# Start-up schedule of the attention phase: second-half q, k and relative-position steps moved earlier, constant-row copies reassigned between engines, later-needed loads deferred

A Trainium2 kernel in raw Bass, reviewed for correctness before it was run.

## The reference

~~~python
import numpy as np
import jax
import jax.numpy as jnp
def _softmax(x, axis=-1):
    return jax.nn.softmax(x, axis=axis)
def _gelu(x):
    return jax.nn.gelu(x, approximate=True)
def _silu(x):
    return jax.nn.silu(x)
def _sigmoid(x):
    return jax.nn.sigmoid(x)
def _layernorm(x, axis=-1, eps=1e-05):
    m = jnp.mean(x, axis=axis, keepdims=True)
    v = jnp.var(x, axis=axis, keepdims=True)
    return (x - m) / jnp.sqrt(v + eps)
def _scatter_add(tgt, idx, src, axis=0):
    return tgt.at[idx].add(src)
def _segment_sum(src, seg, n):
    return jax.ops.segment_sum(src, seg, n)
kernel_name = 'mk_conv_seq_d2_conv_nhwc768_r4_d220d0'
def setup_inputs(seed: int=0):
    np.random.seed(seed)
    _w = jnp.asarray
    def _rec_inputs():
        import jax
        import jax.numpy as jnp
        _gk = jax.random.key(seed)
        x = -0.0004039 + 1 * jax.random.normal(jax.random.fold_in(_gk, 1), (4, 16, 16, 192), jnp.float32)
        return x
    x = _rec_inputs()
    def _L0_conv_setup():
        import jax, jax.numpy as jnp
        import numpy as np
        B, H, W, C = (4, 16, 16, 192)
        NH = 12
        HD = C // NH
        WS = 14
        MLP = 768
        SCALE = HD ** (-0.5)
        EPS = 1e-06
        def _layernorm(x, g, b):
            m = jnp.mean(x, axis=-1, keepdims=True)
            v = jnp.var(x, axis=-1, keepdims=True)
            return (x - m) * jax.lax.rsqrt(v + EPS) * g + b
        key = jax.random.key(seed)
        ks = jax.random.split(key, 8)
        p = lambda k, shape: jax.random.normal(k, shape, jnp.float32) * 0.02
        return {'x': jax.random.normal(ks[0], (B, H, W, C), jnp.float32), 'ln1_g': jnp.ones((C,), jnp.float32), 'ln1_b': jnp.zeros((C,), jnp.float32), 'qkv_w': p(ks[1], (C, 3 * C)), 'qkv_b': jnp.zeros((3 * C,), jnp.float32), 'proj_w': p(ks[2], (C, C)), 'proj_b': jnp.zeros((C,), jnp.float32), 'rel_pos_h': p(ks[3], (2 * WS - 1, HD)), 'rel_pos_w': p(ks[4], (2 * WS - 1, HD)), 'ln2_g': jnp.ones((C,), jnp.float32), 'ln2_b': jnp.zeros((C,), jnp.float32), 'fc1_w': p(ks[5], (C, MLP)), 'fc1_b': jnp.zeros((MLP,), jnp.float32), 'fc2_w': p(ks[6], (MLP, C)), 'fc2_b': jnp.zeros((C,), jnp.float32)}
    _L0_conv_all = _L0_conv_setup()
    _L0_conv_in = {k: v for k, v in _L0_conv_all.items() if k in ('ln1_g', 'ln1_b', 'qkv_w', 'qkv_b', 'proj_w', 'proj_b', 'rel_pos_h', 'rel_pos_w', 'ln2_g', 'ln2_b', 'fc1_w', 'fc1_b', 'fc2_w', 'fc2_b')}
    del _L0_conv_all
    def _L1_conv_setup():
        import jax, jax.numpy as jnp
        import numpy as np
        def _dht(x):
            f = jnp.fft.fftn(x)
            return f.real + f.imag
        key = jax.random.key(seed)
        ks = jax.random.split(key, 5)
        B, H, W, C = (2, 32, 64, 192)
        nb, fac = (8, 1)
        bs = C // nb
        scale = 0.02
        x = jax.random.normal(ks[0], (B, H, W, C), dtype=jnp.float32)
        w1 = scale * jax.random.normal(ks[1], (2, nb, bs, bs * fac), dtype=jnp.float32)
        b1 = scale * jax.random.normal(ks[2], (2, nb, bs * fac), dtype=jnp.float32)
        w2 = scale * jax.random.normal(ks[3], (2, nb, bs * fac, bs), dtype=jnp.float32)
        b2 = scale * jax.random.normal(ks[4], (2, nb, bs), dtype=jnp.float32)
        return {'x': x, 'w1': w1, 'b1': b1, 'w2': w2, 'b2': b2}
    _L1_conv_all = _L1_conv_setup()
    _L1_conv_in = {k: v for k, v in _L1_conv_all.items() if k in ('w1', 'b1', 'w2', 'b2')}
    del _L1_conv_all
    return {'x': x, 'L0_conv_ln1_g': _L0_conv_in['ln1_g'], 'L0_conv_ln1_b': _L0_conv_in['ln1_b'], 'L0_conv_qkv_w': _L0_conv_in['qkv_w'], 'L0_conv_qkv_b': _L0_conv_in['qkv_b'], 'L0_conv_proj_w': _L0_conv_in['proj_w'], 'L0_conv_proj_b': _L0_conv_in['proj_b'], 'L0_conv_rel_pos_h': _L0_conv_in['rel_pos_h'], 'L0_conv_rel_pos_w': _L0_conv_in['rel_pos_w'], 'L0_conv_ln2_g': _L0_conv_in['ln2_g'], 'L0_conv_ln2_b': _L0_conv_in['ln2_b'], 'L0_conv_fc1_w': _L0_conv_in['fc1_w'], 'L0_conv_fc1_b': _L0_conv_in['fc1_b'], 'L0_conv_fc2_w': _L0_conv_in['fc2_w'], 'L0_conv_fc2_b': _L0_conv_in['fc2_b'], 'L1_conv_w1': _L1_conv_in['w1'], 'L1_conv_b1': _L1_conv_in['b1'], 'L1_conv_w2': _L1_conv_in['w2'], 'L1_conv_b2': _L1_conv_in['b2']}
def reference(x, L0_conv_ln1_g, L0_conv_ln1_b, L0_conv_qkv_w, L0_conv_qkv_b, L0_conv_proj_w, L0_conv_proj_b, L0_conv_rel_pos_h, L0_conv_rel_pos_w, L0_conv_ln2_g, L0_conv_ln2_b, L0_conv_fc1_w, L0_conv_fc1_b, L0_conv_fc2_w, L0_conv_fc2_b, L1_conv_w1, L1_conv_b1, L1_conv_w2, L1_conv_b2):
    import jax
    import jax.numpy as jnp
    def _L0_conv_ref(x, ln1_g, ln1_b, qkv_w, qkv_b, proj_w, proj_b, rel_pos_h, rel_pos_w, ln2_g, ln2_b, fc1_w, fc1_b, fc2_w, fc2_b):
        import jax, jax.numpy as jnp
        import numpy as np
        B, H, W, C = (4, 16, 16, 192)
        NH = 12
        HD = C // NH
        WS = 14
        MLP = 768
        SCALE = HD ** (-0.5)
        EPS = 1e-06
        def _layernorm(x, g, b):
            m = jnp.mean(x, axis=-1, keepdims=True)
            v = jnp.var(x, axis=-1, keepdims=True)
            return (x - m) * jax.lax.rsqrt(v + EPS) * g + b
        shortcut = x
        h = _layernorm(x, ln1_g, ln1_b)
        pad_h = -H % WS
        pad_w = -W % WS
        Hp, Wp = (H + pad_h, W + pad_w)
        nwh, nww = (Hp // WS, Wp // WS)
        h = jnp.pad(h, ((0, 0), (0, pad_h), (0, pad_w), (0, 0)))
        xw = h.reshape(B, nwh, WS, nww, WS, C).transpose(0, 1, 3, 2, 4, 5)
        xw = xw.reshape(-1, WS * WS, C)
        Bw = B * nwh * nww
        N = WS * WS
        qkv = xw @ qkv_w + qkv_b
        qkv = qkv.reshape(Bw, N, 3, NH, HD).transpose(2, 0, 3, 1, 4)
        qkv = qkv.reshape(3, Bw * NH, N, HD)
        q, k, v = (qkv[0], qkv[1], qkv[2])
        coords = jnp.arange(WS)[:, None] - jnp.arange(WS)[None, :] + (WS - 1)
        Rh = rel_pos_h[coords]
        Rw = rel_pos_w[coords]
        rq = q.reshape(Bw * NH, WS, WS, HD)
        rel_h = jnp.einsum('bhwc,hkc->bhwk', rq, Rh)
        rel_w = jnp.einsum('bhwc,wkc->bhwk', rq, Rw)
        bias = (rel_h[:, :, :, :, None] + rel_w[:, :, :, None, :]).reshape(Bw * NH, N, N)
        scores = jnp.einsum('bqd,bkd->bqk', q, k) * SCALE + bias
        attn = jax.nn.softmax(scores, axis=-1)
        o = jnp.einsum('bqk,bkd->bqd', attn, v)
        o = o.reshape(Bw, NH, WS, WS, HD).transpose(0, 2, 3, 1, 4).reshape(Bw, WS, WS, C)
        o = o @ proj_w + proj_b
        o = o.reshape(B, nwh, nww, WS, WS, C).transpose(0, 1, 3, 2, 4, 5)
        o = o.reshape(B, Hp, Wp, C)[:, :H, :W, :]
        x1 = shortcut + o
        m = _layernorm(x1, ln2_g, ln2_b)
        m = jax.nn.gelu(m @ fc1_w + fc1_b, approximate=False)
        out = x1 + m @ fc2_w + fc2_b
        return out
    def _L1_conv_ref(x, w1, b1, w2, b2):
        import jax, jax.numpy as jnp
        import numpy as np
        def _dht(x):
            f = jnp.fft.fftn(x)
            return f.real + f.imag
        SPARSITY = 0.01
        FRAC = 1.0
        bias = x
        B, H, W, C = x.shape
        nb = w1.shape[1]
        bs = C // nb
        xf = x.astype(jnp.float32)
        X_k = _dht(xf).reshape(B, H, W, nb, bs)
        X_nk = jnp.roll(jnp.flip(xf, axis=(1, 2)), shift=(1, 1), axis=(1, 2)).reshape(B, H, W, nb, bs)
        total = H // 2 + 1
        kept = int(total * FRAC)
        r0, r1 = (total - kept, min(total + kept, H))
        a = X_k[:, r0:r1, :kept]
        an = X_nk[:, r0:r1, :kept]
        ein = lambda t, w: jnp.einsum('bhwni,nio->bhwno', t, w)
        o1_k = jax.nn.relu(0.5 * (ein(a, w1[0]) - ein(an, w1[1]) + ein(a, w1[1]) + ein(an, w1[0])) + b1[0])
        o1_nk = jax.nn.relu(0.5 * (ein(an, w1[0]) - ein(a, w1[1]) + ein(an, w1[1]) + ein(a, w1[0])) + b1[1])
        o2_k = 0.5 * (ein(o1_k, w2[0]) - ein(o1_nk, w2[1]) + ein(o1_k, w2[1]) + ein(o1_nk, w2[0])) + b2[0]
        o2_nk = 0.5 * (ein(o1_nk, w2[0]) - ein(o2_k, w2[1]) + ein(o1_nk, w2[1]) + ein(o2_k, w2[0])) + b2[1]
        s = o2_k + o2_nk
        s = jnp.sign(s) * jnp.maximum(jnp.abs(s) - SPARSITY, 0.0)
        full = jnp.zeros((B, H, W, nb, bs), jnp.float32).at[:, r0:r1, :kept].set(s)
        full = full.reshape(B, H, W, C)
        out = _dht(full) / full.size
        return out.astype(x.dtype) + bias
    def _gn(v, G=32, eps=1e-05):
        B_, H_, W_, C_ = v.shape
        g = v.reshape(B_, H_, W_, G, C_ // G)
        m = jnp.mean(g, axis=(1, 2, 4), keepdims=True)
        s = jnp.var(g, axis=(1, 2, 4), keepdims=True)
        return ((g - m) / jnp.sqrt(s + eps)).reshape(v.shape)
    def _ln_c(v, eps=1e-06):
        m = jnp.mean(v, axis=-1, keepdims=True)
        s = jnp.var(v, axis=-1, keepdims=True)
        return (v - m) / jnp.sqrt(s + eps)
    def _ln_t(v, eps=1e-05):
        m = jnp.mean(v, axis=-1, keepdims=True)
        s = jnp.var(v, axis=-1, keepdims=True)
        return (v - m) / jnp.sqrt(s + eps)
    def _to_tokens(v):
        B_, H_, W_, C_ = v.shape
        return v.reshape(B_, H_ * W_, C_)
    def _from_tokens(t, like):
        return t.reshape(like.shape)
    x = _L0_conv_ref(x, L0_conv_ln1_g, L0_conv_ln1_b, L0_conv_qkv_w, L0_conv_qkv_b, L0_conv_proj_w, L0_conv_proj_b, L0_conv_rel_pos_h, L0_conv_rel_pos_w, L0_conv_ln2_g, L0_conv_ln2_b, L0_conv_fc1_w, L0_conv_fc1_b, L0_conv_fc2_w, L0_conv_fc2_b)
    x = _L1_conv_ref(x, L1_conv_w1, L1_conv_b1, L1_conv_w2, L1_conv_b2)
    return x
_drawn_inputs = setup_inputs
def setup_inputs(seed=0):
    import zlib
    import numpy as np
    out = dict(_drawn_inputs(seed))
    spreads = {'L0_conv_ln1_g': (1.0, 0.6),
     'L0_conv_ln1_b': (0.0, 0.8),
     'L0_conv_qkv_b': (0.0, 0.283),
     'L0_conv_proj_b': (0.0, 0.1),
     'L0_conv_ln2_g': (1.0, 0.6),
     'L0_conv_ln2_b': (0.0, 0.8),
     'L0_conv_fc1_b': (0.0, 0.285),
     'L0_conv_fc2_b': (0.0, 0.1)}
    factors = {'L0_conv_qkv_w': 6.804,
     'L0_conv_rel_pos_h': 8.0,
     'L0_conv_rel_pos_w': 8.0,
     'L1_conv_w1': 8.0,
     'L1_conv_b1': 64.0,
     'L1_conv_w2': 8.0,
     'L1_conv_b2': 64.0}
    for name, (base, spread) in spreads.items():
        noise = np.random.default_rng([zlib.crc32(name.encode()), seed]).standard_normal(out[name].shape)
        drawn = base * np.exp(spread * noise) if base else spread * noise
        out[name] = jnp.asarray(drawn.astype(out[name].dtype))
    for name, factor in factors.items():
        out[name] = (out[name] * factor).astype(out[name].dtype)
    return out
~~~

## The kernel before

This version passed the check below.

Parts that the change does not touch are left out, as marked.

~~~python
from contextlib import ExitStack
import concourse.bass as bass
from concourse import mybir
import numpy as np
F32 = mybir.dt.float32
F32R = mybir.dt.float32r
ALU = mybir.AluOpType
ACT = mybir.ActivationFunctionType
AX = mybir.AxisListType
B, H, W, C = 4, 16, 16, 192
NH, HD, WS = 12, 16, 14
MLP = 768
EPS = 1e-6
CF = C // 2
NT = B * H * W // 128
HH = NH // 2
WIN = WS * WS
HWIN = WIN // 2
GC = B * WIN
QB, QR, QN = GC, GC + 128, GC + 256
PADB = (WS - 2) * WS
PADR = WS * (WS - 2) + (WS - 2) * 2
KB, KPB = GC, GC + 112
KR = KPB + PADB
KPR = KR + 128
KN = KPR + PADR
BIG = 1e30
NB = 8
BS = C // NB
SHRINK = 0.01
NW = 9
CAS = C + 1
# ... lines 33 to 165 left out
def build(nc, a):
    place = bank_order()
    ctx = ExitStack()
    with ctx:
        def sb(name, shape, dt=F32):
            return ctx.enter_context(nc.sbuf_tensor(name, shape, dt))
        def sem(name):
            return ctx.enter_context(nc.semaphore(name))
        bank = [ctx.enter_context(nc.psum_tensor(f"bank{i}", [128, 512], F32)) for i in range(8)]
# ... lines 175 to 205 left out
        nmr = sb("nmr", [128, NT])
        zeros = sb("zeros", [128, 128])
        wproj = sb("wproj", [CF, 2, C])
        with ExitStack() as early:
            wqkv = early.enter_context(nc.sbuf_tensor("wqkv", [CF, 2, 3 * C], F32))
            early.enter_context(nc.sbuf_tensor("beside_wqkv", [CF, 2 * MLP - 6 * C], F32))
            wf1_raw = early.enter_context(nc.sbuf_tensor("wf1_raw", [CF, 2, MLP], F32))
        wf1 = sb("wf1", [CF, 2, 2, MLP], F32R)
        wf2 = sb("wf2", [128, 6, C])
        half4 = sb("half4", [CF, NB // 2])
        w12 = sb("w12", [CF, 2, 2, 2, BS])
        b1c = sb("b1c", [CF, 2, 2])
        b20c = sb("b20c", [CF, 2])
        b2r = sb("b2r", [128, 2, C])
        NOP, NOK, OWN = 6, 6, 5
        Q_STEPS = [(0, 0), (0, 1), (0, 2)]
        K_STEPS = [(0, 3), (0, 4), (0, 5)]
        R_STEPS = [(1, 2), (1, 3), (1, 4), (1, 5)]
        W_STEPS = [(8, 3), (9, 3), (10, 3), (11, 3)]
        L_STEPS = [(NH, 5), (NH + 1, 1)]
        E_LAG = 18
        negmax = sb("negmax", [128, 2, 16])
        negmax2 = sb("negmax2", [128, 2, 2, 2, 8])
        maxt = sb("maxt", [32, 2, 128], F32R)
        def raw(t):
            return t.bitcast(F32)
        ARENA = 32512
        QF_AT = 8 * QN + 4 * QN + 4 * KN + 2 * WS * 84
        with ExitStack() as last:
            last.enter_context(nc.sbuf_tensor("ahead_of_last", [128, QF_AT], F32))
            q_last = last.enter_context(nc.sbuf_tensor("q_last", [128, QN], F32R))
            k_last = last.enter_context(nc.sbuf_tensor("k_last", [128, KN], F32R))
        arena = sb("arena", [128, ARENA])
        with ExitStack() as scores:
            qop = scores.enter_context(nc.sbuf_tensor("qop", [128, OWN, QN], F32R))
            kop = scores.enter_context(nc.sbuf_tensor("kop", [128, OWN, KN], F32R))
        with ExitStack() as mlp:
            h2t = mlp.enter_context(nc.sbuf_tensor("h2t", [CF, 2, 2, 1024], F32R))
        later = sb("later", [128, OWN * QN + OWN * KN])
        def layout(*items, at=0):
            views = []
# ... lines 247 to 284 left out
        def qo(h):
            return qop[:, h % NOP] if h % NOP < OWN else q_last[:, :]
        def ko(h):
            return kop[:, h % NOK] if h % NOK < OWN else k_last[:, :]
        xn_at = vaug_at + 11 * NH * 32
        xn = arena[:, xn_at:xn_at + NT * C].rearrange("p (t c) -> p t c", t=NT)
        qw = arena[0:CF, xn_at:xn_at + 1024]
        rows_at = xn_at + NT * C
        rows_k = arena[64:128, rows_at:rows_at + KN]
        rows_q = arena[96:128, 0:QN]
        wf1_f32, = layout((CF, (2, MLP), F32))
        x1_at = 2 * MLP + 2 * 1024
# ... lines 297 to 340 left out
        small_in = sem("small_in")
        weights_in = sem("weights_in")
        relw_in = [sem(f"relw_in{i}") for i in range(2)]
        wqkv_in = sem("wqkv_in")
        bv_in = sem("bv_in")
        rows_in = sem("rows_in")
        late_in = sem("late_in")
        wf1_in = sem("wf1_in")
        wf1_high = sem("wf1_high")
# ... lines 350 to 352 left out
        tables_in = sem("tables_in")
        qrows_set = sem("qrows_set")
        qrows_copied = sem("qrows_copied")
        krows_set = [sem(f"krows_set{i}") for i in range(NOK)]
        set_up = sem("set_up")
        zeros_set = sem("zeros_set")
# ... lines 359 to 375 left out
        k_loaded = [sem(f"k_loaded{i}") for i in range(NOK)]
        r_loaded = [sem(f"r_loaded{i}") for i in range(NOP)]
        max_found = sem("max_found")
        max_high = sem("max_high")
# ... lines 380 to 405 left out
        GROUPS = [(0, 2 * WIN), (2 * WIN, 4 * WIN), (GC, QN)]
# ... lines 407 to 432 left out
        def q_rows(h, part):
            f, j = h // HH, h % HH
            src = q2[j:j + HH * (HD - 1) + 1:HH, f, part, None, :].to_broadcast([HD, 2, QN])
            return raw(qo(h)[32 * part:32 * part + 32]), raw(src)
        block = ctx.enter_context(nc.Block())
        @block.sync
        def _(sp):
            for i in range(4):
                sp.dma_start(xt[:, 2 * i:2 * i + 2], xd[:, 2 * i:2 * i + 2]).then_inc(x_in[i], 16)
            sp.dma_start(wqkv[:], a["qkv_w_dj"].rearrange("(f p) n -> p f n", f=2)).then_inc(wqkv_in, 16)
            sp.wait_ge(x_in[3], 16)
            sp.dma_start(relw[:, 0], a["relw"][:, 0]).then_inc(relw_in[0], 16)
            sp.dma_start(rows_k, a["krows"]).then_inc(rows_in, 16)
            sp.dma_start(rows_q, a["qrows"]).then_inc(rows_in, 16)
            sp.dma_start(relw[:, 1], a["relw"][:, 1]).then_inc(relw_in[1], 16)
            sp.wait_ge(qrows_set, 1)
            src = qop[120:126, None, 0].to_broadcast([6, OWN - 1, QN])
            sp.dma_start(raw(qop[120:126, 1:OWN]), raw(src)).then_inc(qrows_copied, 16)
            for g in range(3):
                sp.wait_ge(*is_read(("q", 0, g)))
            for h in range(OWN):
                if h == 1:
                    sp.wait_ge(r_loaded[0], 16)
                for part in range(2):
                    dst, src = q_rows(h, part)
                    sp.dma_start(dst, src).then_inc(q_first[h], 16)
            sp.dma_start(wproj[:], a["proj_w"].rearrange("(f p) n -> p f n", f=2)).then_inc(weights_in, 16)
            sp.dma_start(wf2[:], a["fc2_w"].rearrange("(m p) n -> p m n", m=6)).then_inc(weights_in, 16)
            def load_maxima(h):
                sp.wait_ge(*is_read(("mx", h)))
                sp.dma_start(raw(qo(h)[126:128, 0:GC]), raw(maxt[0:16, h % 2, 0:HWIN])).then_inc(maxg_loaded[h % 2], 16)
                sp.dma_start(raw(qo(h)[126:128, QB:QN]), raw(maxt[16:32:4, h % 2])).then_inc(maxw_loaded[h % 2], 16)
            for h in range(NH):
                load_maxima(h)
                if h == 1:
                    sp.wait_ge(*is_full(("rel", 1, 1, 1)))
                    sp.dma_start(raw(k_last[64:128, :]), raw(kop[64:128, 0])).then_inc(krows_set[OWN], 16)
                    sp.dma_start(raw(q_last[120:126, :]), raw(qop[120:126, 0])).then_inc(qrows_copied, 16)
            for n in range(4):
                sp.wait_ge(*is_read(("f2", n)))
                sp.dma_start(sd[:, 2 * n:2 * n + 2], y[:, 2 * n:2 * n + 2]).then_inc(y_stored, 16)
            sp.wait_ge(y_stored, 64)
            sw = scratch.rearrange("b h w c -> (b h) w c")
            sp.dma_start(y2[0:64, :, :], sw[:, 0:8, :]).then_inc(y2_in, 16)
            sp.dma_start(y2[64:128, 0, :], sw[:, 8, :]).then_inc(y2_in, 16)
            sp.dma_start(y2[64:128, 1:8, :], sw[:, W - 1:W // 2:-1, :]).then_inc(y2_in, 16)
            od = a["out"].rearrange("b h w c -> (b h) w c")
            for n in range(4):
                sp.wait_ge(*is_read(("ic", n)))
                sp.dma_start(od[:, 2 * n:2 * n + 2, :], res[0:64, 2 * n:2 * n + 2, :]).then_inc(out_stored, 16)
            sp.wait_ge(out_stored, 16 * 9)
        @block.gpsimd
        def _(pool):
            nc.gpsimd.memset(zeros[:], 0.0).then_inc(zeros_set, 1)
            nc.gpsimd.memset(mhalf[:], -0.5).then_inc(set_up, 1)
            nc.gpsimd.memset(h1t[:, :, QB + 112:QR], 0.0).then_inc(set_up, 1)
            for f in range(2):
                nc.gpsimd.memset(raw(relc[:, f, :, :, QB + 112:QR]), 0.0).then_inc(set_up, 1)
            nc.gpsimd.memset(negmax[:], 0.0).then_inc(set_up, 1)
            pool.wait_ge(set_up, 5)
            def scales(ln, t0, n):
                nc.gpsimd.tensor_tensor(rstd[:, ln, t0:t0 + n], veps[:, ln, t0:t0 + n], mhalf[:, 0:n],
                                        ALU.pow).then_inc(rstd_done, 1)
            for i in range(4):
# ... lines 497 to 500 left out
            def halves(row):
                return row.rearrange("n o -> (n o)").rearrange("(f p) -> p f", p=CF)
            later_inputs = (
                    (pb[:], a["proj_b"].partition_broadcast(128)),
                    (f2b[:], a["fc2_b"].partition_broadcast(128)),
                    (f1b[:], a["fc1_b"].rearrange("(m p) -> p m", p=128)),
                    (ln2[:, :, 0], a["ln2_g"].rearrange("(f p) -> p f", p=CF)),
                    (ln2[:, :, 1], a["ln2_b"].rearrange("(f p) -> p f", p=CF)),
                    (half4[:], a["half4"]),
                    (b20c[:], halves(a["b2"][0])),
                    (b2r[:, 0], a["b2"][0].rearrange("n o -> (n o)").partition_broadcast(128)),
                    (b2r[:, 1], a["b2"][1].rearrange("n o -> (n o)").partition_broadcast(128)),
                    (b1c[:, 0], halves(a["b1"][0])),
                    (b1c[:, 1], halves(a["b1"][1])),
                    (w12[:, 0, 0], a["w1"][0].rearrange("(f n) i o -> (n i) f o", f=2)),
                    (w12[:, 0, 1], a["w1"][1].rearrange("(f n) i o -> (n i) f o", f=2)),
                    (w12[:, 1, 0], a["w2"][0].rearrange("(f n) i o -> (n i) f o", f=2)),
                    (w12[:, 1, 1], a["w2"][1].rearrange("(f n) i o -> (n i) f o", f=2)))
            for dst, src in later_inputs[:12]:
                pool.dma_start(dst, src, allow_slow_non_contiguous=True).then_inc(late_in, 16)
            stage_tables = ((fw, "fw"), (cas, "cas"), (fg, "fg"), (ig, "ig"), (iw14, "iw14"), (iw8, "iw8"))
            def pad_k(f):
                pool.wait_ge(*is_read(("k", f, 2)))
                for at, n in ((KPB + 16, PADB - 16), (KPR, PADR)):
                    nc.gpsimd.tensor_copy(k2[:, f, :, at:at + n],
                                          k2[:, f, :, KPB:KPB + 1].to_broadcast([CF, 2, n])).then_inc(k_padded, 1)
            def load_k(h):
                f, j = h // HH, h % HH
                if h == OWN:
                    pool.wait_ge(*is_full(("rel", 1, 1, 1)))
                if h >= NOK:
                    pool.wait_ge(*is_full(("E", h - NOK, 4)))
                    pool.wait_ge(*is_full(("E", h - NOK, 5)))
                for g in range(3):
                    pool.wait_ge(*is_read(("k", f, g)))
                pool.wait_ge(k_padded, 2 * (f + 1))
                for copy in range(2):
                    pool.dma_start(raw(ko(h)[32 * copy:32 * copy + 32]),
                                   raw(k2[j:j + HH * (HD - 1) + 1:HH, f])).then_inc(k_loaded[h % NOK], 16)
            pool.wait_ge(rows_in, 32)
            pool.wait_ge(rstd_done, 4)
            nc.gpsimd.tensor_copy(kop[64:128, 2], rows_k).then_inc(krows_set[2], 1)
            pool.wait_ge(krows_set[2], 1)
            pad_k(0)
            load_k(0)
            for f in range(2):
                for j in range(HH):
                    h = f * HH + j
                    o = h % NOP
                    if h >= OWN:
                        if h >= NOP:
                            pool.wait_ge(*is_full(("E", h - NOP, 4)))
                            pool.wait_ge(*is_full(("E", h - NOP, 5)))
                        for g in range(3):
                            pool.wait_ge(*is_read(("q", f, g)))
                        for part in range(2):
                            dst, src = q_rows(h, part)
                            pool.dma_start(dst, src).then_inc(q_loaded[o], 16)
                    for axis in range(2):
                        for p in range(2):
                            pool.wait_ge(*is_read(("rel", f, axis, p)))
                    if h == 0:
                        pool.wait_ge(qrows_set, 1)
                    pool.dma_start(raw(qo(h)[64:120]),
                                   raw(relc[j:j + HH * (WS - 1) + 1:HH, f])).then_inc(r_loaded[o], 16)
                    if h == OWN - 1:
                        for c in range(2):
                            pool.dma_start(wf1_raw[:, c], a["fc1_w"][CF * c:CF * c + CF, :]).then_inc(wf1_in, 16)
                        for dst, src in later_inputs[12:]:
                            pool.dma_start(dst, src, allow_slow_non_contiguous=True).then_inc(late_in, 16)
                    if h + 1 < NH:
                        load_k(h + 1)
                    if h < 2:
                        pool.wait_ge(k_padded, 2)
                        pool.wait_ge(krows_set[2 + h], 1)
                        nc.gpsimd.tensor_copy(kop[64:128, 3 + h], rows_k).then_inc(krows_set[3 + h], 1)
                    if h == OWN - 1:
                        pool.wait_ge(krows_set[4], 1)
                        pad_k(1)
            for i in range(NOP):
                pool.wait_ge(r_loaded[i], 16 * len(range(i, HH, NOP)))
            for h in range(NH - NOK, NH):
                pool.wait_ge(k_loaded[h % NOK], 32 * (h // NOK + 1))
            pool.wait_ge(late_in, 15 * 16)
            for c in range(2):
                pool.dma_start(wf1_f32[:, c], a["fc1_w"][CF * c:CF * c + CF, :]).then_inc(wf1_again, 16)
            for t in range(NT):
                nc.gpsimd.tensor_tensor(xt[:, t], xt[:, t], pb[:], ALU.add).then_inc(xpb_done, 1)
            nc.gpsimd.tensor_tensor(wsum[:, 0], w12[:, 1, 0], w12[:, 1, 1], ALU.add).then_inc(wsum_done, 1)
            nc.gpsimd.tensor_tensor(wsum[:, 1], w12[:, 1, 0], w12[:, 1, 1], ALU.subtract).then_inc(wsum_done, 1)
            pool.wait_ge(wsum_done, 2)
            for i in range(2):
                for x in range(2):
                    nc.gpsimd.tensor_tensor(
                        wbd[:, i, x].rearrange("p f (n o) -> p f n o", n=NB // 2),
                        (w12[:, 0, x] if i == 0 else wsum[:, x])[:, :, None].to_broadcast([CF, 2, NB // 2, BS]),
                        half4[:, None, :, None].to_broadcast([CF, 2, NB // 2, BS]), ALU.mult).then_inc(wbd_done, 1)
            pool.wait_ge(wbd_done, 4)
            nc.gpsimd.tensor_tensor(wps[:], wbd[:, 1, 0], wbd[:, 1, 1], ALU.add).then_inc(wps_done, 1)
            pool.wait_ge(*is_full(("pvw", NH // 2 - 1)))
            for dst, name in stage_tables:
                pool.dma_start(dst, a[name]).then_inc(tables_in, 16)
            nc.gpsimd.tensor_tensor(bsum, b2r[:, 0], b2r[:, 1], ALU.add).then_inc(bsum_done, 1)
            for i in range(2):
                pool.wait_ge(veps_done, 5 + i)
                scales(1, 4 * i, 4)
            for n in range(4):
                pool.wait_ge(*is_read(("pr", n)))
                for t in (2 * n, 2 * n + 1):
                    nc.gpsimd.tensor_tensor(x1b[:, t], x1[:, t], f2b[:], ALU.add).then_inc(x1b_done, 1)
        def grid_read(eng, f, bp, into):
            key = ("hT", bp, f)
            eng.wait_ge(*is_full(key))
            into(win(h1t[:, f], "G", 2 * bp, 2), nat(ps(key)[0:CF, :], "G", 2)).then_inc(h1_grid[f], 1)
        def edges_read(f, bp, into):
            key = ("hT", bp, f)
            into(win(h1t[:, f], "B", 2 * bp, 2), nat(ps(key)[0:CF, :], "B", 2))
            into(win(h1t[:, f], "R", 2 * bp, 2), nat(ps(key)[0:CF, :], "R", 2)).then_inc(emptied(key), 1)
        def outputs_read(eng, copy, f, bp):
            key = ("oT", f, bp)
            eng.wait_ge(*is_full(key))
            if bp < 2:
                ins = copy(nat(ot[:, f, 512 * bp:512 * bp + 512], "G", 2),
                           ps(key)[0:CF, 0:2 * WIN].rearrange("p (b h w) -> p b h w", b=2, h=WS))
            else:
                copy(nat(ot[:, f], "B", B), ps(key)[0:CF, 0:112].rearrange("p (b h w) -> p b h w", b=B, h=2))
                ins = copy(nat(ot[:, f], "R", B),
                           ps(key)[0:CF, 128:256].rearrange("p (b h w) -> p b h w", b=B, h=H))
            ins.then_inc(emptied(key), 1)
        def fa_places(n):
            return (lambda bank: bank[0:CF, 0:400].rearrange("p (t m) -> p t m", t=2)[:, :, 0:128]
                    .rearrange("p t (m h) -> p t m h", m=16),
                    lambda row: row.rearrange("p (m g) -> p m g", m=16)[:, :, 16 * n:16 * n + 16]
                    .rearrange("p m (t h) -> p t m h", t=2))
        def flipped(copy, n, f):
            src = ps(("fa", n, f))[0:CF, 0:400].rearrange("p (t m) -> p t m", t=2)
            dst = an[:, f].rearrange("p (v g) -> p v g", v=NW)[:, :, 16 * n:16 * n + 16]
            return copy(dst.rearrange("p v (t h) -> p t v h", t=2),
                        src[:, :, 128:200].rearrange("p t (v h) -> p t v h", v=NW))
        def ia_places(n):
# ... lines 641 to 648 left out
        def interleaved(t):
            return t[:, :, 0:C].rearrange("p j (k s) -> p j s k", s=2)
        def ib_read(eng, copy, n):
            key = ("ib", n)
            eng.wait_ge(*is_full(key))
            dst = ibq[:, 2 * n:2 * n + 2]
            copy(interleaved(dst), by_parity(key))
            copy(dst[:, :, C:C + 1], by_parity(key)[:, :, 0, 0:1]).then_inc(emptied(key), 1)
        def k_places(key, f, g, part):
            c0, c1 = GROUPS[g]
# ... lines 659 to 664 left out
        def _(act):
# ... lines 666 to 685 left out
            def rel_high(f, axis, p):
                key = ("rel", f, axis, p)
                act.wait_ge(*is_full(key))
                for src, dst in rel_pieces(axis, ps(key)[0:84, :], p, relc[:, f, axis, 0]):
                    ins = nc.scalar.copy(dst, src)
                ins.then_inc(r_high, 1)
            def q_high_part(f, g):
                key, (c0, c1), bq = ("q", f, g), GROUPS[g], bqkv[:, f:f + 1]
                act.wait_ge(*is_full(key))
# ... lines 695 to 704 left out
                                         ACT.Identity, bias=bq)
                nc.scalar.activation(q2[:, f, 0, c0:c1], src, ACT.Identity, bias=bq).then_inc(q_high, 1)
            def k_high_part(f, g):
                key = ("k", f, g)
                act.wait_ge(*is_full(key))
                dst, src = k_places(key, f, g, 0)
                nc.scalar.activation(dst, src, ACT.Identity, bias=bqkv[:, 2 + f:3 + f]).then_inc(k_high, 1)
            q_high_part(0, 0)
            k_high_part(0, 0)
            grid_read(act, 0, 1, scaled(0))
            edges_read(0, 1, scaled(0))
            for g in (1, 2):
                q_high_part(0, g)
            for g in (1, 2):
                k_high_part(0, g)
            act.wait_ge(rows_in, 32)
            nc.scalar.copy(qop[96:128, 0], rows_q).then_inc(qrows_set, 1)
            for n in range(4):
                rel_high(0, *divmod(n, 2))
            nc.scalar.copy(kop[64:128, 0], rows_k).then_inc(krows_set[0], 1)
            for n in range(NH + 4):
                for u in range(6):
                    if (n, u) in Q_STEPS:
                        q_high_part(1, Q_STEPS.index((n, u)))
                    if (n, u) in K_STEPS:
                        k_high_part(1, K_STEPS.index((n, u)))
                    if (n, u) in R_STEPS:
                        rel_high(1, *divmod(R_STEPS.index((n, u)), 2))
                    if (n, u) in W_STEPS:
                        c, x = divmod(W_STEPS.index((n, u)), 2)
                        act.wait_ge(wf1_in, 16 * (c + 1))
                        act.wait_ge(late_in, 15 * 16)
                        cols = slice(MLP // 2 * x, MLP // 2 * (x + 1))
                        nc.scalar.activation(wf1[:, 0, c, cols], wf1_raw[:, c, cols], ACT.Identity,
                                             scale=ln2[:, c, 0:1]).then_inc(wf1_high, 1)
                    m, e = divmod(6 * n + u - E_LAG, 6)
# ... lines 741 to 756 left out
                    if u == 2 and 1 <= n <= NH:
# ... lines 758 to 760 left out
                        if h >= 2:
                            act.wait_ge(maxg_loaded[h % 2], 16 * (h // 2))
                            act.wait_ge(maxw_loaded[h % 2], 16 * (h // 2))
                        nc.scalar.copy(maxt[:, h % 2], ps(key)[0:32, 0:128]).then_inc(emptied(key), 1)
                    if e == 1 and 0 <= m - 1 < NH:
                        key = ("pvg", m - 1)
                        act.wait_ge(*is_full(key))
                        nc.scalar.copy(ev[:, m - 1], ps(key)[:, 0:WIN]).then_inc(emptied(key), 1)
            nc.scalar.activation(gelu_warm[:], negmax[:, 0, 0:1], ACT.Gelu)
            for bp in (2, 0, 1):
                outputs_read(act, nc.scalar.copy, 0, bp)
            act.wait_ge(*is_full("w2T"))
            nc.scalar.copy(w2t.rearrange("p x f c -> p (x f c)"), ps("w2T")[0:CF, 0:4 * CF]).then_inc(emptied("w2T"), 1)
            act.wait_ge(late_in, 15 * 16)
            def h2_high_part(bp):
                for f in range(2):
                    key = ("mT", bp, f)
                    act.wait_ge(*is_full(key))
                    nc.scalar.copy(h2t[:, 0, f, 512 * bp:512 * bp + 512], ps(key)[0:CF, :]).then_inc(h2_high, 1)
            h2_high_part(0)
            act.wait_ge(*is_read("f1c"))
# ... lines 782 to 789 left out
            for n in range(4):
                key = ("fa", n, 1)
                act.wait_ge(*is_full(key))
                src, dst = fa_places(n)
                nc.scalar.copy(dst(half1), src(ps(key)))
                flipped(nc.scalar.copy, n, 1).then_inc(emptied(key), 1)
            for n in range(4):
                key = ("fb", n)
                act.wait_ge(*is_full(key))
                nc.scalar.copy(interleaved(fbp[:, 2 * n:2 * n + 2]), by_parity(key)).then_inc(fb_kept, 1)
            def difference_kept(f, p):
                key, (c0, c1) = ("m1", f, p), ((0, 252), (252, 504), (504, 576))[p]
                act.wait_ge(*is_full(key))
                nc.scalar.copy(od[:, f, c0:c1], ps(key)[0:CF, 256:256 + c1 - c0]).then_inc(od_kept, 1)
            def mixed(f, p):
                c0, c1 = ((0, 252), (252, 504), (504, 576))[p]
# ... lines 806 to 813 left out
            for n in range(3):
                key = ("ia", 1, n)
                act.wait_ge(*is_full(key))
                src, dst = ia_places(n)
                nc.scalar.copy(dst(half1), src(ps(key))).then_inc(emptied(key), 1)
            for n in (0, 2):
                ib_read(act, nc.scalar.copy, n)
            outd = a["out"].rearrange("b h w c -> (b h) w c")
            for n in range(4):
# ... lines 823 to 830 left out
        def _(dve):
# ... lines 832 to 867 left out
            def rel_low(f, axis, p):
# ... lines 869 to 874 left out
                ins.then_inc(emptied(key), 1)
            def q_low(f, g):
                key, (c0, c1) = ("q", f, g), GROUPS[g]
                dve.wait_ge(q_high, 3 * f + g + 1)
# ... lines 879 to 898 left out
                rows, tiles = (HWIN, 2) if n < 4 else ((112, 1), (128, 1))[n - 4]
                t = 2 * n if n < 4 else 4 + n
                nc.vector.tensor_tensor(
                    vaug[0:rows, t:t + tiles, :, 0:HD],
                    ps(key)[0:rows, 0:tiles * C].rearrange("p (t h d) -> p t h d", t=tiles, h=NH),
                    bv[0:rows, None].to_broadcast([rows, tiles, C]).rearrange("p t (h d) -> p t h d", h=NH),
                    ALU.add).then_inc(emptied(key), 1)
            values(0)
            q_low(0, 0)
            k_low(0, 0)
            for g in (1, 2):
                q_low(0, g)
            turned(0)
            for g in (1, 2):
                k_low(0, g)
            dve.wait_ge(rows_in, 32)
            nc.vector.tensor_copy(kop[64:128, 1], rows_k).then_inc(krows_set[1], 1)
            for n in range(4):
                rel_low(0, *divmod(n, 2))
            recips = [0]
            def over_sums(key, src, rd, dst):
                dve.wait_ge(*is_full(key))
                nc.vector.reciprocal(rd, src[:, :, :, HD]).then_inc(rden_done, 1)
                recips[0] += 1
                dve.wait_ge(rden_done, recips[0])
                nc.vector.tensor_tensor(dst, src[:, :, :, 0:HD], rd[:, :, :, None].to_broadcast(list(dst.shape)),
                                        ALU.mult).then_inc(emptied(key), 1)
            def tokens_g(u, n):
                key = ("eT", u, n)
                over_sums(key, ps(key)[0:HWIN, :].rearrange("p (h b d) -> p h b d", h=4, b=B),
                          rden[:, u, 4 * n:4 * n + 4],
                          on[:, u].rearrange("p b (h d) -> p h b d", h=NH)[:, 4 * n:4 * n + 4])
# ... lines 931 to 939 left out
            def second_half(n, u):
                if (n, u) in Q_STEPS:
                    q_low(1, Q_STEPS.index((n, u)))
                if (n, u) == Q_STEPS[-1]:
                    turned(1)
                if (n, u) in K_STEPS:
                    k_low(1, K_STEPS.index((n, u)))
                if (n, u) in R_STEPS:
                    rel_low(1, *divmod(R_STEPS.index((n, u)), 2))
            def edges_kept(i):
                key = ("pvw", i)
                dve.wait_ge(*is_full(key))
                nc.vector.tensor_copy(evw[:, i], ps(key)[:, 0:128]).then_inc(emptied(key), 1)
            dve.wait_ge(set_up, 5)
            for n in range(1, 6):
                values(n)
            for n in range(NH + 3):
                for u in range(6):
                    if n < NH:
                        key = ("S", n, u)
                        dve.wait_ge(*is_full(key))
                        if u == 0 and n >= 2:
                            dve.wait_ge(max_split, n - 1)
                        rows, cols, width, at = (HWIN, 2, WIN, 2 * u) if u < 4 else (
                            (128, 1, KR - KB, 8), (128, 1, KN - KR, 12))[u - 4]
                        nc.vector.tensor_reduce(negmax[0:rows, n % 2, at:at + cols],
                                                ps(key)[0:rows, 0:cols * width].rearrange("p (t k) -> p t k", t=cols),
                                                AX.X, ALU.max, negate=True).then_inc(emptied(key), 1)
                    if u > 0:
                        second_half(n, u - 1)
                    if u == 0 and n >= 6 and n % 2 == 0:
                        edges_kept((n - 6) // 2)
# ... lines 972 to 1021 left out
            residual(3)
            dve.wait_ge(late_in, 15 * 16)
            dve.wait_ge(*is_full("f1c"))
            nc.vector.tensor_tensor(f1s[:], ps("f1c")[:, 0:6], f1b[:], ALU.add).then_inc(emptied("f1c"), 1)
# ... lines 1026 to 1111 left out
        def _(pe):
            mm = nc.tensor.matmul
            def kept_busy(passes):
                for _ in range(passes):
                    mm(bank[7][:, 0:128], zeros[:], zeros[:], start=True, stop=True)
            pe.wait_ge(zeros_set, 1)
            kept_busy(13)
# ... lines 1119 to 1130 left out
            def rel(f, axis, p):
# ... lines 1132 to 1138 left out
                for i in range(8):
                    r = 8 * p + i
                    rhs = qb[:, :, r, :] if axis == 0 else qw[:, 64 * r:64 * r + 64]
                    ins = mm(ps(key)[0:84, 64 * i:64 * i + 64], relw[:, axis, r % WS], rhs, start=True, stop=True)
                ins.then_inc(filled(key), 1)
            def values(n):
# ... lines 1145 to 1153 left out
                ins.then_inc(filled(key), 1)
            def product(name, f, g):
                key, (c0, c1), x = (name, f, g), GROUPS[g], "qk".index(name)
                pe.wait_ge(*is_free(key))
# ... lines 1158 to 1167 left out
            tokens_turned(0)
            kept_busy(6)
            pe.wait_ge(wqkv_in, 16)
            product("q", 0, 0)
            product("k", 0, 0)
            tokens_turned(1)
            values(0)
            pe.wait_ge(set_up, 2)
            for name in "qk":
                for g in (1, 2):
                    product(name, 0, g)
            for n in range(4):
                rel(0, *divmod(n, 2))
            for n in range(1, 6):
                values(n)
            def maxima(h):
                o = h % NOP
                for u in range(6):
                    key = ("S", h, u)
                    if u == 0:
                        if h < OWN:
                            pe.wait_ge(q_first[o], 32)
                        else:
                            pe.wait_ge(q_loaded[o], 32 * (h // NOP + (o == OWN)))
                        if h == OWN:
                            pe.wait_ge(qrows_copied, 32)
                        pe.wait_ge(r_loaded[o], 16 * (h // NOP + 1))
                        pe.wait_ge(k_loaded[h % NOK], 32 * (h // NOK + 1))
                        pe.wait_ge(krows_set[h % NOK], 16 if h % NOK == OWN else 1)
                    pe.wait_ge(*is_free(key))
                    if u < 4:
                        for t in range(2):
                            c0 = WIN * u + HWIN * t
                            ins = mm(ps(key)[0:HWIN, WIN * t:WIN * t + WIN], qo(h)[0:126, c0:c0 + HWIN],
                                     ko(h)[0:126, WIN * u:WIN * u + WIN], start=True, stop=True)
                    else:
                        q0, k0, k1 = ((QB, KB, KR), (QR, KR, KN))[u - 4]
                        ins = mm(ps(key)[:, 0:k1 - k0], qo(h)[0:126, q0:q0 + 128], ko(h)[0:126, k0:k1],
                                 start=True, stop=True)
                    ins.then_inc(filled(key), 1)
                    yield
            def shifted(h):
                o = h % NOP
                for u in range(6):
# ... lines 1212 to 1227 left out
                    for c0, rows, at in chunks:
                        ins = mm(ps(key)[0:rows, at:at + n], ko(h)[:, c0:c0 + rows], rhs, start=True, stop=True)
                    ins.then_inc(filled(key), 1)
                    yield
# ... lines 1232 to 1281 left out
            for n in range(NH + 3):
                first = maxima(n) if n < NH else None
                for u in range(6):
# ... lines 1285 to 1287 left out
                    if first:
                        next(first)
                    if (n, u) in Q_STEPS:
                        product("q", 1, Q_STEPS.index((n, u)))
                    if (n, u) in K_STEPS:
                        product("k", 1, K_STEPS.index((n, u)))
                    if (n, u) in R_STEPS:
                        rel(1, *divmod(R_STEPS.index((n, u)), 2))
                    if 0 <= m < NH:
                        next(second)
# ... lines 1298 to 1311 left out
            for bp in (2, 0, 1):
                for f in range(2):
# ... lines 1314 to 1325 left out
                    ins.then_inc(filled(key), 1)
            pe.wait_ge(late_in, 15 * 16)
            pe.wait_ge(weights_in, 32)
            for n in range(4):
                key = ("pr", n)
# ... lines 1331 to 1334 left out
                for t in range(2):
                    for c in range(2):
                        ins = mm(ps(key)[:, C * t:C * t + C], ot[:, c, 128 * (2 * n + t):128 * (2 * n + t) + 128],
                                 wproj[:, c], start=c == 0, stop=c == 1)
                ins.then_inc(filled(key), 1)
            pe.wait_ge(wbd_done, 4)
# ... lines 1341 to 1356 left out
            pe.wait_ge(wf1_again, 32)
            pe.wait_ge(late_in, 15 * 16)
            pe.wait_ge(*is_free("f1c"))
            for m in range(6):
# ... lines 1361 to 1495 left out
_INS = {"x": "x", "L0_conv_ln1_g": "ln1_g", "L0_conv_ln1_b": "ln1_b", "L0_conv_qkv_w": "qkv_w",
# ... lines 1497 to 1500 left out
def kernel(**inputs):
# ... lines 1502 to 1525 left out
    for name, v in {**given, **tables()}.items():
        arrays[f"in_{name}"] = v
        aps[name] = nc.dram_tensor(f"in_{name}", v.shape, mybir.dt.from_np(v.dtype), kind="ExternalInput").ap()
    aps["scratch"] = nc.dram_tensor("scratch", (B, H, W, C), F32, kind="Internal").ap()
    aps["out"] = nc.dram_tensor("out_dram", (B, H, W, C), F32, kind="ExternalOutput").ap()
# ... lines 1531 to 1534 left out
~~~

## The change

The author wants the first attention heads to start sooner and the early DMA traffic to carry only what those heads need. Two of the second half's q products run before the head loop, and the remaining q, k and relative-position steps move up and spread out through `Q_STEPS`, `K_STEPS` and `R_STEPS`. The constant q rows are copied by GpSimd instead of ScalarE, and VectorE's copy of the k rows moves behind `values`. Loads of q for heads 3 and 4, the MLP and projection weights and the small late inputs are pushed back to nearer their use.

~~~diff
--- before.py
+++ after.py
@@ -217,11 +217,11 @@
         b1c = sb("b1c", [CF, 2, 2])
         b20c = sb("b20c", [CF, 2])
         b2r = sb("b2r", [128, 2, C])
         NOP, NOK, OWN = 6, 6, 5
-        Q_STEPS = [(0, 0), (0, 1), (0, 2)]
-        K_STEPS = [(0, 3), (0, 4), (0, 5)]
-        R_STEPS = [(1, 2), (1, 3), (1, 4), (1, 5)]
+        Q_STEPS = [(-1, 0), (-1, 1), (0, 1)]
+        K_STEPS = [(0, 2), (0, 3), (0, 4)]
+        R_STEPS = [(0, 5), (1, 1), (1, 3), (1, 5)]
         W_STEPS = [(8, 3), (9, 3), (10, 3), (11, 3)]
         L_STEPS = [(NH, 5), (NH + 1, 1)]
         E_LAG = 18
         negmax = sb("negmax", [128, 2, 16])
@@ -449,26 +449,30 @@
             src = qop[120:126, None, 0].to_broadcast([6, OWN - 1, QN])
             sp.dma_start(raw(qop[120:126, 1:OWN]), raw(src)).then_inc(qrows_copied, 16)
             for g in range(3):
                 sp.wait_ge(*is_read(("q", 0, g)))
-            for h in range(OWN):
-                if h == 1:
-                    sp.wait_ge(r_loaded[0], 16)
+            def load_q(h):
                 for part in range(2):
                     dst, src = q_rows(h, part)
                     sp.dma_start(dst, src).then_inc(q_first[h], 16)
-            sp.dma_start(wproj[:], a["proj_w"].rearrange("(f p) n -> p f n", f=2)).then_inc(weights_in, 16)
-            sp.dma_start(wf2[:], a["fc2_w"].rearrange("(m p) n -> p m n", m=6)).then_inc(weights_in, 16)
+            load_q(0)
+            sp.wait_ge(r_loaded[0], 16)
+            for h in range(1, OWN - 2):
+                load_q(h)
             def load_maxima(h):
                 sp.wait_ge(*is_read(("mx", h)))
                 sp.dma_start(raw(qo(h)[126:128, 0:GC]), raw(maxt[0:16, h % 2, 0:HWIN])).then_inc(maxg_loaded[h % 2], 16)
                 sp.dma_start(raw(qo(h)[126:128, QB:QN]), raw(maxt[16:32:4, h % 2])).then_inc(maxw_loaded[h % 2], 16)
             for h in range(NH):
                 load_maxima(h)
+                if h < 2:
+                    load_q(OWN - 2 + h)
                 if h == 1:
                     sp.wait_ge(*is_full(("rel", 1, 1, 1)))
                     sp.dma_start(raw(k_last[64:128, :]), raw(kop[64:128, 0])).then_inc(krows_set[OWN], 16)
                     sp.dma_start(raw(q_last[120:126, :]), raw(qop[120:126, 0])).then_inc(qrows_copied, 16)
+            sp.dma_start(wproj[:], a["proj_w"].rearrange("(f p) n -> p f n", f=2)).then_inc(weights_in, 16)
+            sp.dma_start(wf2[:], a["fc2_w"].rearrange("(m p) n -> p m n", m=6)).then_inc(weights_in, 16)
             for n in range(4):
                 sp.wait_ge(*is_read(("f2", n)))
                 sp.dma_start(sd[:, 2 * n:2 * n + 2], y[:, 2 * n:2 * n + 2]).then_inc(y_stored, 16)
             sp.wait_ge(y_stored, 64)
@@ -515,10 +519,8 @@
                     (w12[:, 0, 0], a["w1"][0].rearrange("(f n) i o -> (n i) f o", f=2)),
                     (w12[:, 0, 1], a["w1"][1].rearrange("(f n) i o -> (n i) f o", f=2)),
                     (w12[:, 1, 0], a["w2"][0].rearrange("(f n) i o -> (n i) f o", f=2)),
                     (w12[:, 1, 1], a["w2"][1].rearrange("(f n) i o -> (n i) f o", f=2)))
-            for dst, src in later_inputs[:12]:
-                pool.dma_start(dst, src, allow_slow_non_contiguous=True).then_inc(late_in, 16)
             stage_tables = ((fw, "fw"), (cas, "cas"), (fg, "fg"), (ig, "ig"), (iw14, "iw14"), (iw8, "iw8"))
             def pad_k(f):
                 pool.wait_ge(*is_read(("k", f, 2)))
                 for at, n in ((KPB + 16, PADB - 16), (KPR, PADR)):
@@ -538,9 +540,11 @@
                     pool.dma_start(raw(ko(h)[32 * copy:32 * copy + 32]),
                                    raw(k2[j:j + HH * (HD - 1) + 1:HH, f])).then_inc(k_loaded[h % NOK], 16)
             pool.wait_ge(rows_in, 32)
             pool.wait_ge(rstd_done, 4)
+            nc.gpsimd.tensor_copy(qop[96:128, 0], rows_q).then_inc(qrows_set, 1)
             nc.gpsimd.tensor_copy(kop[64:128, 2], rows_k).then_inc(krows_set[2], 1)
+            pool.wait_ge(qrows_set, 1)
             pool.wait_ge(krows_set[2], 1)
             pad_k(0)
             load_k(0)
             for f in range(2):
@@ -558,16 +562,15 @@
                             pool.dma_start(dst, src).then_inc(q_loaded[o], 16)
                     for axis in range(2):
                         for p in range(2):
                             pool.wait_ge(*is_read(("rel", f, axis, p)))
-                    if h == 0:
-                        pool.wait_ge(qrows_set, 1)
                     pool.dma_start(raw(qo(h)[64:120]),
                                    raw(relc[j:j + HH * (WS - 1) + 1:HH, f])).then_inc(r_loaded[o], 16)
-                    if h == OWN - 1:
+                    if h == HH:
                         for c in range(2):
                             pool.dma_start(wf1_raw[:, c], a["fc1_w"][CF * c:CF * c + CF, :]).then_inc(wf1_in, 16)
-                        for dst, src in later_inputs[12:]:
+                    if h == OWN - 1:
+                        for dst, src in later_inputs:
                             pool.dma_start(dst, src, allow_slow_non_contiguous=True).then_inc(late_in, 16)
                     if h + 1 < NH:
                         load_k(h + 1)
                     if h < 2:
@@ -716,13 +719,14 @@
             for g in (1, 2):
                 q_high_part(0, g)
             for g in (1, 2):
                 k_high_part(0, g)
+            for n in range(4):
+                rel_high(0, *divmod(n, 2))
             act.wait_ge(rows_in, 32)
-            nc.scalar.copy(qop[96:128, 0], rows_q).then_inc(qrows_set, 1)
-            for n in range(4):
-                rel_high(0, *divmod(n, 2))
             nc.scalar.copy(kop[64:128, 0], rows_k).then_inc(krows_set[0], 1)
+            for g in range(2):
+                q_high_part(1, g)
             for n in range(NH + 4):
                 for u in range(6):
                     if (n, u) in Q_STEPS:
                         q_high_part(1, Q_STEPS.index((n, u)))
@@ -910,10 +914,8 @@
                 q_low(0, g)
             turned(0)
             for g in (1, 2):
                 k_low(0, g)
-            dve.wait_ge(rows_in, 32)
-            nc.vector.tensor_copy(kop[64:128, 1], rows_k).then_inc(krows_set[1], 1)
             for n in range(4):
                 rel_low(0, *divmod(n, 2))
             recips = [0]
             def over_sums(key, src, rd, dst):
@@ -952,8 +954,12 @@
                 nc.vector.tensor_copy(evw[:, i], ps(key)[:, 0:128]).then_inc(emptied(key), 1)
             dve.wait_ge(set_up, 5)
             for n in range(1, 6):
                 values(n)
+            dve.wait_ge(rows_in, 32)
+            nc.vector.tensor_copy(kop[64:128, 1], rows_k).then_inc(krows_set[1], 1)
+            for g in range(2):
+                q_low(1, g)
             for n in range(NH + 3):
                 for u in range(6):
                     if n < NH:
                         key = ("S", n, u)
@@ -1179,8 +1185,10 @@
             for n in range(4):
                 rel(0, *divmod(n, 2))
             for n in range(1, 6):
                 values(n)
+            for g in range(2):
+                product("q", 1, g)
             def maxima(h):
                 o = h % NOP
                 for u in range(6):
                     key = ("S", h, u)
~~~

## The check

The check is the build for the chip, then a run in the instruction-level simulator with its race detector on. The run must end, and the outputs must be finite and agree with the reference within bounds. The ways it can end:

A. it passes
B. a data race: two accesses to the same memory (SBUF, PSUM or DRAM) that nothing orders, a PSUM bank conflict among them
C. a semaphore race: a wait that different increments can meet, or an increment or clear that is not ordered with a wait and can change what the wait sees
D. deadlock or hang: instructions wait on each other for ever, whether the build finds the cycle, the simulator stops, or the run times out
E. NaN or inf turns up in an output or on the way
F. wrong values: finite, but they differ from the reference by more than the check allows
G. a read of memory that was never written or still holds another tile's data, or an access out of bounds
H. the build refuses the kernel: no space, an operand or instruction that the hardware rules do not allow, or a check of the builder such as low-precision accumulation
I. the chip stops the program with an error

## The review, before the run

**PSUM order (least trust).** `place = bank_order()` takes no arguments and is not shown. `Q_STEPS` and the other step lists are local to `build`, so the bank plan cannot follow the new steps. TensorE must still fill each bank in the planned order.
- New order: `values(1..5)`, q(1,0), q(1,1), S(0,0), S(0,1), q(1,2), S(0,2), k(1,0), S(0,3), k(1,1), S(0,4), k(1,2), S(0,5), rel(1,0,0). The other rel steps follow at (1,1), (1,3) and (1,5).
- Among q, k, rel and `values` nothing changes places. Only their order against S, and rel against `mx` of head 0, moves.
- If q(1,0) sat behind S(0,0) in one bank, `pe.wait_ge(*is_free(key))` would never return. With `E_LAG = 18` E and the PV products do not use their banks until n = 3. They are the natural home for these keys, so a shared S bank looks unlikely.

**Step coverage.** The pairs (-1,0) and (-1,1) never match in the loops. ScalarE, VectorE and TensorE each gain a `for g in range(2)` in front. `Q_STEPS.index((0, 1))` gives g = 2, and `turned(1)` still fires on `Q_STEPS[-1]`. K gives 0..2, and R gives all four (axis, p). Step u = 5 was already used by K and R.

**Waits of the early q steps.**
- VectorE's `q_low(1, g)` needs `q_high` at 4 and 5. ScalarE supplies these after `rel_high(0, ...)`.
- ScalarE waits for TensorE's product, which follows `values(1..5)`. VectorE drains those before its own q work, so no cycle arises.
- Overwriting `qw` for f = 1 is safe. A full q(1,0) follows all rel(0) matmuls in TensorE order, and ScalarE has already waited on each.

**`qop[96:128, 0]`.** GpSimd writes it and increments `qrows_set` once, to 1. `pool.wait_ge(qrows_set, 1)` stands before the DMA into `qo(0)[64:120]`, so the overlap on rows 96–119 is ordered. SP waits for the same value before it copies rows 120:126. TensorE gets the write through `r_loaded[0]`. An F32R copy on GpSimd is already used for `kop`.

**`kop[64:128, 1]`.** VectorE still issues one increment, and `maxima(1)` waits on `krows_set[1]`. `rows_k` stays live, since GpSimd reads it for slots 3 and 4.

**q loads on SP.** Heads 0, 1, 2 are loaded first, head 3 after `load_maxima(0)`, head 4 after `load_maxima(1)`.
- ScalarE reads `mx` of heads 0 and 1 at (1,2) and (2,2). TensorE needs `q_first[3]` and `q_first[4]` at n = 3 and n = 4, so there is no cycle.
- Each `q_first` still reaches 32.
- Rows 120:126 of heads 1–4 get no direct `qrows_copied` wait in `maxima`. TensorE's `pe.wait_ge(qrows_copied, 16)` ahead of the head loop orders them, exactly as before.

**`q_last` and `k_last`.** Both SP and `load_k(OWN)` still wait on a full rel(1,1,1). That remains the last of the q, k and rel products, at (1,5).

**Deferred loads.**
- `late_in` still totals 15·16 = 240, all issued at h = 4. Every visible wait asks for 240, the earliest being ScalarE at (8,3).
- `wf1_raw` loads at h = 6, after E of head 0. ScalarE needs it at (8,3), and GpSimd waits on nothing that late. It aliases `wf1[:, 1]`, and `W_STEPS` write only `wf1[:, 0]`.
- `weights_in` still reaches 32 after head 11's maxima, before TensorE's `pr`. `wproj` and `wf2` are dedicated tiles.

**Buffer reuse.** The late `q_first` reads of `q2[:, 0]` do not meet the f = 1 writes. Any later reuse is ordered through TensorE's `q_first` wait. `wf1_f32` at offset 0 is still guarded by the unchanged `r_loaded` waits.

**Numerics and shapes.** No arithmetic, shape or dtype changes. The moved copies cover the same rows.

A 0.79, B 0.06, C 0.02, D 0.08, E 0.01, F 0.01, G 0.02, H 0.01, I 0.00

Forecast: A

## The result

The version failed with a data race.

~~~text
RaceCondition: Serialization hazard (Pool instruction with Q7 core 0 reading SBUF partitions 96-111 then Pool instruction with Q7 core 2 reading SBUF partitions 96-111): the earlier instruction is Pool instruction #17 and engine Pool is only synchronized with Pool instructions through #15 when the current instruction issues; two Q7 cores both reading, or both writing, the same 16 SBUF partitions at the same time can corrupt data and hang the Pool engine (seen on trn2 hardware). Make the Pool engine wait for the earlier instruction's completion before it issues the current one.
Earlier instruction:
I-161 :  PL TensorCopy wait:S[rstd_done]>=4 out=[dt.float32r@qop_set+499200:[[5200, 32], [1, 1040]]] in=[dt.float32@arena_set+3121152:[[32512, 32], [1, 1040]]]  update:S[qrows_set]++1
Current instruction:
I-162 :  PL TensorCopy out=[dt.float32r@kop_set+445648:[[6920, 64], [1, 1384]]] in=[dt.float32@arena_set+2111024:[[32512, 64], [1, 1384]]]  update:S[krows_set2]++1
~~~

## The repair

A later version passed the same check. Against the failing version:

~~~diff
--- before.py
+++ after.py
@@ -536,20 +536,20 @@
                 for g in range(3):
                     pool.wait_ge(*is_read(("k", f, g)))
                 pool.wait_ge(k_padded, 2 * (f + 1))
                 for copy in range(2):
                     pool.dma_start(raw(ko(h)[32 * copy:32 * copy + 32]),
                                    raw(k2[j:j + HH * (HD - 1) + 1:HH, f])).then_inc(k_loaded[h % NOK], 16)
             pool.wait_ge(rows_in, 32)
             pool.wait_ge(rstd_done, 4)
             nc.gpsimd.tensor_copy(qop[96:128, 0], rows_q).then_inc(qrows_set, 1)
+            pool.wait_ge(qrows_set, 1)
             nc.gpsimd.tensor_copy(kop[64:128, 2], rows_k).then_inc(krows_set[2], 1)
-            pool.wait_ge(qrows_set, 1)
             pool.wait_ge(krows_set[2], 1)
             pad_k(0)
             load_k(0)
             for f in range(2):
                 for j in range(HH):
                     h = f * HH + j
                     o = h % NOP
                     if h >= OWN:
                         if h >= NOP:
~~~

## Why

The fault lies in two neighbouring GpSimd copies in the start-up code:

`nc.gpsimd.tensor_copy(qop[96:128, 0], rows_q).then_inc(qrows_set, 1)`
`nc.gpsimd.tensor_copy(kop[64:128, 2], rows_k).then_inc(krows_set[2], 1)`

Both waits, `pool.wait_ge(qrows_set, 1)` and `pool.wait_ge(krows_set[2], 1)`, stand after the second copy. When the second copy issues, nothing has waited for the first. The message says this in instruction numbers: the earlier copy is Pool instruction #17, and Pool is synchronized only through #15.

The hazard is not one of shared bytes.
- `rows_q` is arena columns 0 to 1039, since QN = 784 + 256 = 1040.
- `rows_k` begins at arena column 30256, because 2111024 − 64·32512 = 30256, and it is 1384 wide.
- The outputs are slot 0 of `qop` and slot 2 of `kop`, which are different tensors.

What the copies share is partitions 96–127, and they reach them through different Q7 cores. The message puts core 0 on partitions 96–111 in the first copy and core 2 on them in the second. That fits cores being counted in groups of 16 from each instruction's start partition. A copy from 96 over 32 partitions uses cores 0 and 1. A copy from 64 over 64 partitions puts cores 0 and 1 on 64–95, core 2 on 96–111 and core 3 on 112–127.

By that count cores 2 and 3 have no share of the first copy. They could start on the second while cores 0 and 1 are still streaming 1040 elements from the same partitions. The message names the reads; by the same count the writes to partitions 96–127 overlap too, but the report does not list them.

The version before had no such pair. ScalarE made the `qop[96:128, 0]` copy, and GpSimd's only copy at this point was `kop[64:128, 2]`, followed by its wait and then `pad_k(0)`. Moving the q rows to GpSimd created the pair.

The repair moves one line: `pool.wait_ge(qrows_set, 1)` now stands between the two copies. `qrows_set` is the first copy's own completion semaphore, so the second copy cannot issue until every core has finished the first. This cures the fault, because the overlap in time is gone; it does not merely quieten the checker.

`pool.wait_ge(krows_set[2], 1)` is unchanged. It still separates the copy that starts at partition 64 from `pad_k(0)`, which works on the 96 partitions of `k2` and so cannot start at 64. In its old place the `qrows_set` wait already served the later DMA into `qo(h)[64:120]`, and it still precedes that DMA in its new place.

The rest of the change has nothing to do with the failure. The new `Q_STEPS`, `K_STEPS` and `R_STEPS`, the early q products, the deferred loads and the moved VectorE copy all remain in the version that passed. That run also shows that, with the one line moved, no other fault that the check can see remains. It does not settle how often the overlap would do damage, or whether the writes alone would have been refused.

## On a chip

It can, according to the tool message, which says that two Q7 cores reading or writing the same 16 partitions at the same time "can corrupt data and hang the Pool engine (seen on trn2 hardware)". The Trainium skill's GPSIMD Engine Reference supports one part of the mechanism, since a core starts its share of the next Pool instruction without waiting for the other cores, although the harm it documents is a stale read after another core's write. Its map of core k to partitions 16k to 16k+15 does not say that the count shifts with an instruction's start partition; that comes from the message. No chip run of this kernel is shown.

## The review in hindsight

The gap is in the paragraph on `qop[96:128, 0]`, which is true as far as it goes: "GpSimd writes it and increments `qrows_set` once, to 1. `pool.wait_ge(qrows_set, 1)` stands before the DMA into `qo(0)[64:120]`, so the overlap on rows 96–119 is ordered." It checked the copy against the DMAs and TensorE, and never against the next GpSimd instruction. It did not ask whether program order on one engine is enough, or whether accesses to different bytes can conflict.

The remark "An F32R copy on GpSimd is already used for `kop`" judged the copy by its dtype and passed over its start partition. The diff shows starts of 96 and 64 on adjacent lines, with both waits below them.

The unchanged code also gave a hint. `pool.wait_ge(krows_set[2], 1)` before `pad_k(0)` and `pool.wait_ge(krows_set[4], 1)` before `pad_k(1)` each separate a copy that starts at partition 64 from one on the 96 partitions of `k2`, which cannot start at 64, although the bytes are unrelated. Asking what those waits were for could have led to the missing one.

The review's main worry, the bank order, was closed by the repaired version's pass, which kept the new steps. Its chance for B was 0.06.

## What to carry to other kernels

When an instruction is moved onto GpSimd, compare the partition range and start partition of its inputs and outputs with those of the GpSimd instructions before and after it, including any beyond the immediate neighbours whose completion nothing waits for in between. A wait placed after both instructions orders later work, but not the pair itself.
